# Opening of the CIN kernel: first-pair x copy in its own buffer, per-tile loads and semaphores for layer 0, W1 load split over two queues

A Trainium2 kernel in raw Bass, reviewed for correctness before it was run.

## The reference

~~~python
import numpy as np
import jax
import jax.numpy as jnp
def _softmax(x, axis=-1):
    return jax.nn.softmax(x, axis=axis)
def _gelu(x):
    return jax.nn.gelu(x, approximate=True)
def _silu(x):
    return jax.nn.silu(x)
def _sigmoid(x):
    return jax.nn.sigmoid(x)
def _layernorm(x, axis=-1, eps=1e-05):
    m = jnp.mean(x, axis=axis, keepdims=True)
    v = jnp.var(x, axis=axis, keepdims=True)
    return (x - m) / jnp.sqrt(v + eps)
def _scatter_add(tgt, idx, src, axis=0):
    return tgt.at[idx].add(src)
def _segment_sum(src, seg, n):
    return jax.ops.segment_sum(src, seg, n)
kernel_name = 'mk_rec_standalone_d1_rec_r8_f6c60e'
def setup_inputs(seed: int=0):
    np.random.seed(seed)
    _w = jnp.asarray
    def _rec_inputs():
        import jax
        import jax.numpy as jnp
        _rk = jax.random.key(seed)
        r_x = -0.000520686 + 1.00062 * jax.random.normal(jax.random.fold_in(_rk, 1), (512, 32, 32), jnp.float32)
        return r_x
    r_x = _rec_inputs()
    def _L0_rec_setup():
        import jax, jax.numpy as jnp
        import numpy as np
        def _cin(x, Ws, bs):
            B, F, D = x.shape
            h = x
            directs = []
            n_layers = len(Ws)
            for i, (W, b) in enumerate(zip(Ws, bs)):
                O = W.shape[0]
                H = h.shape[1]
                z = jnp.einsum('bhd,bmd,ohm->bod', h, x, W.reshape(O, H, F))
                z = jax.nn.relu(z + b[None, :, None])
                if i < n_layers - 1:
                    half = O // 2
                    h, direct = (z[:, :half, :], z[:, half:, :])
                else:
                    direct = z
                directs.append(direct)
            out = jnp.concatenate(directs, axis=1)
            return jnp.sum(out, axis=-1)
        key = jax.random.key(seed)
        ks = jax.random.split(key, 4)
        B, F, D = (256, 32, 32)
        x = jax.random.normal(ks[0], (B, F, D), dtype=jnp.float32)
        W0 = jax.random.normal(ks[1], (128, 32 * F), dtype=jnp.float32) * 0.05
        W1 = jax.random.normal(ks[2], (128, 64 * F), dtype=jnp.float32) * 0.05
        W2 = jax.random.normal(ks[3], (1, 64 * F), dtype=jnp.float32) * 0.05
        return {'x': x, 'W0': W0, 'b0': jnp.zeros((128,), jnp.float32), 'W1': W1, 'b1': jnp.zeros((128,), jnp.float32), 'W2': W2, 'b2': jnp.zeros((1,), jnp.float32)}
    _L0_rec_all = _L0_rec_setup()
    _L0_rec_in = {k: v for k, v in _L0_rec_all.items() if k in ('W0', 'b0', 'W1', 'b1', 'W2', 'b2')}
    del _L0_rec_all
    return {'r_x': r_x, 'L0_rec_W0': _L0_rec_in['W0'], 'L0_rec_b0': _L0_rec_in['b0'], 'L0_rec_W1': _L0_rec_in['W1'], 'L0_rec_b1': _L0_rec_in['b1'], 'L0_rec_W2': _L0_rec_in['W2'], 'L0_rec_b2': _L0_rec_in['b2']}
def reference(r_x, L0_rec_W0, L0_rec_b0, L0_rec_W1, L0_rec_b1, L0_rec_W2, L0_rec_b2):
    import jax
    import jax.numpy as jnp
    def _L0_rec_ref(x, W0, b0, W1, b1, W2, b2):
        import jax, jax.numpy as jnp
        import numpy as np
        def _cin(x, Ws, bs):
            B, F, D = x.shape
            h = x
            directs = []
            n_layers = len(Ws)
            for i, (W, b) in enumerate(zip(Ws, bs)):
                O = W.shape[0]
                H = h.shape[1]
                z = jnp.einsum('bhd,bmd,ohm->bod', h, x, W.reshape(O, H, F))
                z = jax.nn.relu(z + b[None, :, None])
                if i < n_layers - 1:
                    half = O // 2
                    h, direct = (z[:, :half, :], z[:, half:, :])
                else:
                    direct = z
                directs.append(direct)
            out = jnp.concatenate(directs, axis=1)
            return jnp.sum(out, axis=-1)
        return _cin(x, (W0, W1, W2), (b0, b1, b2))
    y = _L0_rec_ref(r_x, L0_rec_W0, L0_rec_b0, L0_rec_W1, L0_rec_b1, L0_rec_W2, L0_rec_b2)
    return y
_drawn_inputs = setup_inputs
def setup_inputs(seed=0):
    import zlib
    import numpy as np
    out = dict(_drawn_inputs(seed))
    spreads = {'L0_rec_b0': (0.0, 0.1), 'L0_rec_b1': (0.0, 0.1)}
    factors = {}
    for name, (base, spread) in spreads.items():
        noise = np.random.default_rng([zlib.crc32(name.encode()), seed]).standard_normal(out[name].shape)
        drawn = base * np.exp(spread * noise) if base else spread * noise
        out[name] = jnp.asarray(drawn.astype(out[name].dtype))
    for name, factor in factors.items():
        out[name] = (out[name] * factor).astype(out[name].dtype)
    return out
~~~

## The kernel before

This version passed the check below.

~~~python
from contextlib import ExitStack
import concourse.bass as bass
from concourse import mybir
F32 = mybir.dt.float32
F32R = mybir.dt.float32r
BF16 = mybir.dt.bfloat16
ALU = mybir.AluOpType
ACT = mybir.ActivationFunctionType
AX_X = mybir.AxisListType.X
P = 128
FIELDS = 32
D = 32
CHUNK = 512
PAIR = 2 * CHUNK
HALF = 64
T0 = 5
T1 = 16
SLOTS = T0 + T1
SYM_ROWS = 16 * FIELDS + FIELDS // 2
PARTS = 3
RING = 7
AHEAD = 4
LO_ON_VECTOR = (1, 4, 7, 9, 14, 16, 19)
LO_LAG = 2
B_PAIR = PAIR // D
LAYER2_TILE = 5
BLOCKS = PAIR // P
Q = PAIR // 4
STACKED = T0 - 1
ROUND_AT = {6: 0, 9: 1, 12: 2}
REST_AT = {7: 0, 10: 1}
DIRECT0_AT = 18
H2_AT, DIRECT1_AT = 3, 4
def count_lo(k, on_vector, first=0):
    return sum((s in LO_ON_VECTOR) == on_vector for s in range(first, k + 1))
class Slot:
    def __init__(self, i, k, last=False):
        first = T0 if last else 0
        self.k, self.i = k, i
        self.layer1 = k >= T0
        self.pair = i if self.layer1 else i + 1
        self.tile = k - T0 if self.layer1 else k
        self.before = T0 + SLOTS * i + (k - first)
        self.done = self.before + 1
        self.ring = (T0 + (SLOTS * i if last else 0) + k - first) % RING
        if self.layer1 and self.tile < 2:
            self.spread_free = None if isinstance(i, int) and i == 0 else self.before - 1 - (T0 - first)
        else:
            self.spread_free = self.before - 1
        self.on_vector = k in LO_ON_VECTOR
        self.stacked = k == STACKED
        self.lo = (count_lo(T0 - 1, self.on_vector) + count_lo(SLOTS - 1, self.on_vector) * i
                   + count_lo(k, self.on_vector, first))
class FirstSlot(Slot):
    def __init__(self, k):
        self.k, self.layer1, self.pair, self.tile = k, False, 0, k
        self.before, self.done = k, k + 1
        self.ring = k % RING
        self.on_vector = k in LO_ON_VECTOR
        self.stacked = k == STACKED
        self.lo = count_lo(k, self.on_vector)
def cin_kernel(nc, x, x_wrapped, x_cols, w0_straight, w0_mirrored, b0, w1, b1, w2, b2, sel, ident, pick_b, out):
    n_cols = x.shape[1]
    pairs = n_cols // PAIR
    last = pairs - 1
    q_cols = n_cols // 4
    samples = n_cols // D
    with ExitStack() as ctx:
        def sb(name, shape, dt=F32):
            return ctx.enter_context(nc.sbuf_tensor(name, shape, dt))
        def psum(name, shape):
            return ctx.enter_context(nc.psum_tensor(name, shape, F32))
        def sem(name):
            return ctx.enter_context(nc.semaphore(name))
        w0a = sb("w0a", [P, T0, P])
        w0b = sb("w0b", [P, T0, P])
        w1s = sb("w1s", [P, T1, P])
        w0_hi = sb("w0_hi", [P, T0, P], F32R)
        w0_lo = sb("w0_lo", [P, STACKED, P], F32R)
        w1_hi = sb("w1_hi", [P, T1, P], F32R)
        w1_lo = sb("w1_lo", [P, T1, P], F32R)
        w2s = sb("w2s", [HALF, FIELDS])
        b0s = sb("b0s", [P, 1])
        b1s = sb("b1s", [P, 1])
        b2s = sb("b2s", [P, 1])
        sels = sb("sels", [PARTS * FIELDS, T1, P], BF16)
        idents = sb("idents", [P, P])
        pick_bs = sb("pick_bs", [P, 4])
        xq = sb("xq", [P, Q])
        xq_parts = sb("xq_parts", [P, PARTS, Q], BF16)
        x_rest = sb("x_rest", [PARTS * FIELDS, PAIR])
        xp = sb("xp", [PARTS * FIELDS, PAIR], BF16)
        x4 = sb("x4", [P, PAIR])
        x_shifted = sb("x_shifted", [P, T0, PAIR])
        xt = sb("xt", [P, n_cols // P * FIELDS])
        prod = sb("prod", [P, RING, PAIR])
        hi = sb("hi", [P, RING, PAIR], F32R)
        lo = sb("lo", [P, RING, PAIR], F32R)
        h1 = sb("h1", [P, PAIR])
        h2 = sb("h2", [HALF, PAIR])
        direct = sb("direct", [P, PAIR])
        sums = sb("sums", [P, samples + B_PAIR])
        v = sb("v", [P, BLOCKS * FIELDS])
        z2_in = sb("z2_in", [P, BLOCKS * pairs])
        z2 = sb("z2", [P, BLOCKS * pairs])
        res = sb("res", [P, 4, P + 1])
        xe = psum("xe", [P, 2, 2, CHUNK])
        acc0 = psum("acc0", [P, 2, CHUNK])
        acc1 = psum("acc1", [P, 2, CHUNK])
        parts_dram = nc.dram_tensor("parts_scratch", (P, PARTS, q_cols), BF16, kind="Internal").ap()
        w0_loaded = sem("w0_loaded")
        w1_loaded = sem("w1_loaded")
        small_loaded = sem("small_loaded")
        sel_loaded = sem("sel_loaded")
        final_loaded = sem("final_loaded")
        w0_summed = sem("w0_summed")
        w_hi_ready = sem("w_hi_ready")
        w_lo_ready = sem("w_lo_ready")
        first_part_ready = sem("first_part_ready")
        first_rest_ready = sem("first_rest_ready")
        xq_loaded = sem("xq_loaded")
        part_ready = sem("part_ready")
        rest_ready = sem("rest_ready")
        parts_stored = sem("parts_stored")
        xp_loaded = sem("xp_loaded")
        layer0_loaded = sem("layer0_loaded")
        xt_loaded = sem("xt_loaded")
        xe_ready = sem("xe_ready")
        prod_ready = sem("prod_ready")
        hi_ready = sem("hi_ready")
        lo_vector_ready = sem("lo_vector_ready")
        lo_pool_ready = sem("lo_pool_ready")
        slot_done = sem("slot_done")
        h1_ready = sem("h1_ready")
        direct0_ready = sem("direct0_ready")
        direct1_ready = sem("direct1_ready")
        h2_ready = sem("h2_ready")
        direct_summed = sem("direct_summed")
        u_ready = sem("u_ready")
        v_ready = sem("v_ready")
        z2_summed = sem("z2_summed")
        z2_ready = sem("z2_ready")
        turned = sem("turned")
        z2_final = sem("z2_final")
        res_ready = sem("res_ready")
        stored = sem("stored")
        block = ctx.enter_context(nc.Block())
        x_q = x.rearrange("m (q j i) -> j m q i", j=4, i=Q)
        parts_q = parts_dram.rearrange("(j m) r n -> r m j n", j=4)
        layer0_dmas = 1 + 4 + 1
        x4_source = bass.AP(x.tensor, 0, [[0, 4], [n_cols, FIELDS], [1, n_cols]])
        last_source = bass.AP(x_wrapped.tensor, FIELDS // 2 * n_cols, [[0, 4], [n_cols, FIELDS], [1, n_cols]])
        @block.sync
        def _(sp):
            def load_xq(q):
                sp.dma_start(xq[:, :], x_q[:, :, bass.ds(q, 1), :]).then_inc(xq_loaded, 16)
            def load_parts(q):
                sp.wait_ge(parts_stored, 16 * q)
                sp.wait_ge(xe_ready, T1 * q)
                for r in range(PARTS):
                    sp.dma_start(xp[r * FIELDS:(r + 1) * FIELDS, :].rearrange("p (j i) -> p j i", i=Q),
                                 parts_q[r][:, :, bass.ds(q * Q, Q)]).then_inc(xp_loaded, 16)
            def load_layer0(q):
                cols = bass.ds(q * PAIR, PAIR)
                sp.dma_start(x4[:, :], x4_source[:, :, cols]).then_inc(layer0_loaded, 16)
                for j in range(4):
                    rows = slice(j * FIELDS, (j + 1) * FIELDS)
                    for_tiles = bass.AP(x_wrapped.tensor, j * n_cols, [[n_cols, FIELDS], [4 * n_cols, STACKED], [1, n_cols]])
                    sp.dma_start(x_shifted[rows, 0:STACKED, :], for_tiles[:, :, cols]).then_inc(layer0_loaded, 16)
                sp.dma_start(x_shifted[:, STACKED, :], last_source[:, :, cols]).then_inc(layer0_loaded, 16)
            def refill(q):
                sp.wait_ge(prod_ready, T0 + SLOTS * (q - 2) + T0)
                load_layer0(q)
                sp.wait_ge(part_ready, PARTS * (q - 1))
                load_xq(q)
                load_parts(q - 1)
            load_layer0(0)
            load_xq(1)
            sp.dma_start(b1s[:, :], b1).then_inc(small_loaded, 16)
            sp.dma_start(w2s[:, :], w2.rearrange("a (h m) -> (a h) m", m=FIELDS)).then_inc(small_loaded, 16)
            sp.dma_start(b2s[:, :], b2).then_inc(small_loaded, 16)
            sp.wait_ge(prod_ready, T0)
            sp.wait_ge(first_rest_ready, 1)
            load_layer0(1)
            sp.dma_start(xt[:, :], x_cols).then_inc(xt_loaded, 16)
            sp.dma_start(idents[:, :], ident).then_inc(final_loaded, 16)
            sp.dma_start(pick_bs[:, :], pick_b).then_inc(final_loaded, 16)
            with sp.Fori(2, pairs) as q:
                refill(q)
            load_parts(last)
            sp.wait_ge(res_ready, 3)
            sp.dma_start(out.rearrange("(q r) c -> q r c", r=4), res[:, :, :]).then_inc(stored, 16)
            sp.wait_ge(stored, 16)
        @block.tensor
        def _(pe):
            def spread(slot):
                if slot.tile == 0:
                    if isinstance(slot.pair, int) and slot.pair == 0:
                        pe.wait_ge(first_part_ready, 4)
                    else:
                        pe.wait_ge(xp_loaded, 16 * PARTS * slot.pair)
                if slot.spread_free is not None:
                    pe.wait_ge(prod_ready, slot.spread_free)
                for c in range(2):
                    mm = pe.matmul(xe[:, slot.tile % 2, c, :], sels[:, slot.tile, :], xp[:, c * CHUNK:(c + 1) * CHUNK],
                                   start=True, stop=True)
                mm.then_inc(xe_ready, 1)
            def contract(slot, c):
                acc = acc1 if slot.layer1 else acc0
                w_hi, w_lo, tiles = (w1_hi, w1_lo, T1) if slot.layer1 else (w0_hi, w0_lo, T0)
                cols = slice(c * CHUNK, (c + 1) * CHUNK)
                if c == 0:
                    pe.wait_ge(hi_ready, slot.done)
                    if slot.stacked:
                        pe.wait_ge(lo_vector_ready if slot.on_vector else lo_pool_ready, slot.lo)
                first, final = slot.tile == 0, slot.tile == tiles - 1
                if slot.stacked:
                    mm = pe.matmul(acc[:, c, :], w_hi[:, slot.tile, :], hi[:, slot.ring, cols], start=False, stop=True)
                    if c == 1:
                        mm.then_inc(slot_done, 1)
                    return
                pe.matmul(acc[:, c, :], w_hi[:, slot.tile, :], hi[:, slot.ring, cols], start=first, stop=False)
                pe.matmul(acc[:, c, :], w_lo[:, slot.tile, :], hi[:, slot.ring, cols], start=False, stop=False)
                if c == 0:
                    pe.wait_ge(lo_vector_ready if slot.on_vector else lo_pool_ready, slot.lo)
                mm = pe.matmul(acc[:, c, :], w_hi[:, slot.tile, :], lo[:, slot.ring, cols], start=False, stop=final)
                if c == 1:
                    mm.then_inc(slot_done, 1)
            def layer2(i, place, free):
                pe.wait_ge(prod_ready, free)
                pe.wait_ge(h2_ready, i + 1)
                for a in range(BLOCKS):
                    mm = pe.matmul(xe[:, place, 0, a * FIELDS:(a + 1) * FIELDS], h2[:, a * P:(a + 1) * P], w2s[:, :],
                                   start=True, stop=True)
                mm.then_inc(u_ready, 1)
            def turn(half, summed):
                pe.wait_ge(direct_summed, summed)
                rows = slice(half * HALF, (half + 1) * HALF)
                for r in range(4):
                    start = half * B_PAIR + r
                    mm = pe.transpose((acc0, acc1)[half][:, 0, r * HALF:(r + 1) * HALF],
                                      sums[rows, start:start + samples - 3:4], idents[rows, rows])
                mm.then_inc(turned, 1)
            def body(i, is_first=False, is_last=False, before_last=False):
                first_k = T0 if is_last else 0
                slots = [Slot(i, k, is_last) for k in range(first_k, SLOTS)]
                after = [] if is_last else [Slot(i + 1, k, before_last) for k in range(T0 if before_last else 0, SLOTS)]
                ahead = slots[AHEAD:] + after[:AHEAD]
                for n, slot in enumerate(slots):
                    if slot.k == 0:
                        pe.wait_ge(h1_ready, 2 * (i + 1))
                        pe.wait_ge(direct0_ready, i + 1)
                    if slot.k == T0 and not is_first:
                        pe.wait_ge(direct1_ready, i)
                        pe.wait_ge(h2_ready, i)
                    if is_last and slot.k == SLOTS - 1:
                        turn(0, pairs)
                    if n < len(ahead) and ahead[n].layer1:
                        if slot.layer1 and slot.tile == LAYER2_TILE + 1 and not is_first:
                            pe.wait_ge(v_ready, i)
                        spread(ahead[n])
                    for c in range(2):
                        contract(slot, c)
                    if slot.layer1 and slot.tile == LAYER2_TILE and not is_first:
                        layer2(i - 1, (slot.tile + 1 + AHEAD) % 2, slot.done + AHEAD - 1)
            pe.wait_ge(w_hi_ready, 1)
            pe.wait_ge(w_lo_ready, 2)
            opening = [FirstSlot(k) for k in range(T0)]
            for slot in opening:
                for c in range(2):
                    contract(slot, c)
            pe.wait_ge(w_hi_ready, 3)
            pe.wait_ge(w_lo_ready, 4)
            pe.wait_ge(sel_loaded, 16)
            body(0, is_first=True)
            with pe.Fori(1, last - 1) as i:
                body(i)
            body(last - 1, before_last=True)
            pe.wait_ge(final_loaded, 32)
            body(last, is_last=True)
            layer2(last, 0, T0 + SLOTS * last + T1)
            turn(1, pairs + 1)
            pe.wait_ge(z2_ready, 1)
            pe.matmul(xe[:, 1, 0, 0:4], z2[:, :], pick_bs[:, :], start=True, stop=True).then_inc(z2_final, 1)
        @block.vector
        def _(dve):
            def take_off(step, q):
                dve.wait_ge(part_ready, PARTS * (q - 1) + step + 1)
                dve.tensor_tensor(xq[:, :], xq[:, :], xq_parts[:, step, :], ALU.subtract).then_inc(rest_ready, 1)
            def multiply(slot):
                if not isinstance(slot.done, int) or slot.done > RING:
                    dve.wait_ge(slot_done, slot.done - RING)
                if slot.layer1:
                    dve.wait_ge(xe_ready, T1 * slot.pair + slot.tile + 1)
                    spread = xe[:, slot.tile % 2, :, :].rearrange("p c n -> p (c n)")
                    dve.tensor_tensor(prod[:, slot.ring, :], spread, h1[:, :], ALU.mult).then_inc(prod_ready, 1)
                else:
                    dve.tensor_tensor(prod[:, slot.ring, :], x_shifted[:, slot.tile, :], x4[:, :],
                                      ALU.mult).then_inc(prod_ready, 1)
            def make_lo(slot):
                dve.wait_ge(hi_ready, slot.done)
                rows = slice(2 * FIELDS, 3 * FIELDS) if slot.stacked else slice(0, P)
                to = hi if slot.stacked else lo
                dve.tensor_tensor(to[rows, slot.ring, :], prod[rows, slot.ring, :], hi[rows, slot.ring, :].bitcast(F32),
                                  ALU.subtract).then_inc(lo_vector_ready, 1)
            def slots_of(slots, after):
                for n, slot in enumerate(slots):
                    multiply(slot)
                    if n >= LO_LAG and slots[n - LO_LAG].on_vector:
                        make_lo(slots[n - LO_LAG])
                    after(slot)
                for slot in slots[-LO_LAG:]:
                    if slot.on_vector:
                        make_lo(slot)
            def sum_direct(i, rows):
                dve.tensor_reduce(sums[rows, bass.ds(i * B_PAIR, B_PAIR)],
                                  direct[rows, :].rearrange("p (b d) -> p b d", d=D), AX_X, ALU.add).then_inc(direct_summed, 1)
            def layer2(i, place):
                dve.wait_ge(u_ready, i + 1)
                dve.tensor_tensor(v[:, :], xe[:, place, 0, 0:BLOCKS * FIELDS],
                                  xt[:, bass.ds(i * (BLOCKS * FIELDS), BLOCKS * FIELDS)], ALU.mult).then_inc(v_ready, 1)
                dve.wait_ge(v_ready, i + 1)
                dve.tensor_reduce(z2_in[:, bass.ds(i * BLOCKS, BLOCKS)], v[:, :].rearrange("p (a m) -> p a m", m=FIELDS),
                                  AX_X, ALU.add).then_inc(z2_summed, 1)
            def body(i, is_first=False, is_last=False):
                def after(slot):
                    if slot.k == T0 - 1:
                        dve.wait_ge(h1_ready, 2 * (i + 1))
                    if not is_last and slot.k in REST_AT:
                        take_off(REST_AT[slot.k], i + 1)
                    if slot.layer1 and slot.tile == LAYER2_TILE + AHEAD:
                        dve.wait_ge(direct0_ready, i + 1)
                        if not is_first:
                            dve.wait_ge(direct1_ready, i)
                        sum_direct(i, slice(0, HALF) if is_first else slice(0, P))
                        if not is_first:
                            layer2(i - 1, (slot.tile + 1) % 2)
                if is_last:
                    dve.wait_ge(h1_ready, 2 * (i + 1))
                else:
                    dve.wait_ge(layer0_loaded, 16 * layer0_dmas * (i + 2))
                slots_of([Slot(i, k, is_last) for k in range(T0 if is_last else 0, SLOTS)], after)
            def after_first(slot):
                if slot.k == 1:
                    dve.wait_ge(w0_loaded, 32)
                    dve.tensor_tensor(w0a[:, :, :], w0a[:, :, :], w0b[:, :, :], ALU.add).then_inc(w0_summed, 1)
                if slot.k == 2:
                    dve.wait_ge(first_part_ready, 1)
                    dve.tensor_tensor(x_rest[:, :], x4[0:PARTS * FIELDS, :], xp[:, :], ALU.subtract).then_inc(first_rest_ready, 1)
                if slot.k == 3:
                    dve.wait_ge(w_hi_ready, 1)
                    dve.tensor_tensor(w0_lo[:, :, :], w0a[:, 0:STACKED, :], w0_hi[:, 0:STACKED, :].bitcast(F32),
                                      ALU.subtract).then_inc(w_lo_ready, 1)
                    mid = slice(FIELDS, 2 * FIELDS)
                    dve.tensor_tensor(w0_hi[mid, STACKED, :], w0a[mid, STACKED, :], w0_hi[mid, STACKED, :].bitcast(F32),
                                      ALU.subtract).then_inc(w_lo_ready, 1)
            dve.wait_ge(layer0_loaded, 16 * layer0_dmas)
            slots_of([FirstSlot(k) for k in range(T0)], after_first)
            third = slice(2 * FIELDS, 3 * FIELDS)
            dve.wait_ge(first_part_ready, 2)
            dve.tensor_tensor(x_rest[third, :], x_rest[third, :], xp[third, :], ALU.subtract).then_inc(first_rest_ready, 1)
            body(0, is_first=True)
            dve.wait_ge(xt_loaded, 16)
            with dve.Fori(1, last) as i:
                body(i)
            body(last, is_last=True)
            dve.wait_ge(direct1_ready, pairs)
            sum_direct(pairs, slice(HALF, P))
            layer2(last, 0)
            dve.wait_ge(turned, 2)
            dve.tensor_copy(res[:, :, HALF:P], acc1[:, 0, 0:4 * HALF].rearrange("p (r a) -> p r a", a=HALF)).then_inc(res_ready, 1)
            dve.wait_ge(z2_final, 1)
            dve.tensor_copy(res[:, :, P:P + 1], xe[:, 1, 0, 0:4].rearrange("p (r a) -> p r a", a=1)).then_inc(res_ready, 1)
        @block.gpsimd
        def _(pool):
            def slots_of(slots):
                for slot in slots:
                    if not slot.on_vector:
                        pool.wait_ge(hi_ready, slot.done)
                        pool.tensor_tensor(lo[:, slot.ring, :], prod[:, slot.ring, :], hi[:, slot.ring, :].bitcast(F32),
                                           ALU.subtract).then_inc(lo_pool_ready, 1)
            slots_of([FirstSlot(k) for k in range(T0)])
            for half in range(2):
                tiles = slice(half * T1 // 2, (half + 1) * T1 // 2)
                pool.wait_ge(w_hi_ready, 2 + half)
                pool.tensor_tensor(w1_lo[:, tiles, :], w1s[:, tiles, :], w1_hi[:, tiles, :].bitcast(F32),
                                   ALU.subtract).then_inc(w_lo_ready, 1)
            with pool.Fori(0, last) as i:
                slots_of([Slot(i, k) for k in range(SLOTS)])
            slots_of([Slot(last, k, True) for k in range(T0, SLOTS)])
        @block.scalar
        def _(act):
            act.dma_start(w0a[:, :, :], w0_straight).then_inc(w0_loaded, 16)
            act.dma_start(w0b[:, :, :], w0_mirrored).then_inc(w0_loaded, 16)
            act.dma_start(sels[:, :, :], sel).then_inc(sel_loaded, 16)
            act.dma_start(w1s[:, :, :], w1).then_inc(w1_loaded, 16)
            act.dma_start(b0s[:, :], b0).then_inc(small_loaded, 16)
            def part(step, q):
                if step:
                    act.wait_ge(rest_ready, 2 * (q - 1) + step)
                else:
                    act.wait_ge(xq_loaded, 16 * q)
                    if not isinstance(q, int) or q > 1:
                        act.wait_ge(parts_stored, 16 * (q - 1))
                act.activation(xq_parts[:, step, :], xq[:, :], ACT.Copy).then_inc(part_ready, 1)
            def store_parts(q):
                act.wait_ge(part_ready, PARTS * q)
                act.dma_start(parts_dram[:, :, bass.ds(q * Q, Q)], xq_parts[:, :, :]).then_inc(parts_stored, 16)
            def make_hi(slot):
                act.wait_ge(prod_ready, slot.done)
                act.activation(hi[:, slot.ring, :], prod[:, slot.ring, :], ACT.Copy).then_inc(hi_ready, 1)
            def leave_hidden0(i, half, is_first=False):
                if half == 0 and not is_first:
                    act.wait_ge(prod_ready, T0 + SLOTS * i)
                act.activation(h1[half * HALF:(half + 1) * HALF, :], acc0[0:HALF, :, :].rearrange("p c n -> p (c n)"),
                               ACT.Relu, bias=b0s[0:HALF, :]).then_inc(h1_ready, 1)
            def leave_direct0(i, done):
                act.wait_ge(slot_done, done)
                if not isinstance(i, int) or i > 0:
                    act.wait_ge(direct_summed, i)
                act.activation(direct[0:HALF, :], acc0[HALF:P, :, :].rearrange("p c n -> p (c n)"), ACT.Relu,
                               bias=b0s[HALF:P, :]).then_inc(direct0_ready, 1)
            def leave_hidden1(i, done):
                act.wait_ge(slot_done, done)
                act.activation(h2[:, :], acc1[0:HALF, :, :].rearrange("p c n -> p (c n)"), ACT.Relu,
                               bias=b1s[0:HALF, :]).then_inc(h2_ready, 1)
            def leave_direct1(i):
                act.wait_ge(direct_summed, i + 1)
                act.activation(direct[HALF:P, :], acc1[HALF:P, :, :].rearrange("p c n -> p (c n)"), ACT.Relu,
                               bias=b1s[HALF:P, :]).then_inc(direct1_ready, 1)
            def body(i, is_first=False, is_last=False):
                first_k = T0 if is_last else 0
                if is_first or is_last:
                    leave_hidden0(i, 0, is_first)
                    leave_hidden0(i, 1, is_first)
                for slot in [Slot(i, k, is_last) for k in range(first_k, SLOTS)]:
                    make_hi(slot)
                    if not (is_first or is_last) and slot.k < 2:
                        leave_hidden0(i, slot.k)
                    if not is_first and slot.k == (T0 if is_last else H2_AT):
                        leave_hidden1(i - 1, T0 + SLOTS * i)
                    if not is_first and slot.k == (T0 + 1 if is_last else DIRECT1_AT):
                        leave_direct1(i - 1)
                    if not is_last:
                        if slot.k in ROUND_AT:
                            part(ROUND_AT[slot.k], i + 1)
                            if ROUND_AT[slot.k] == PARTS - 1:
                                store_parts(i + 1)
                        if slot.k == DIRECT0_AT:
                            leave_direct0(i + 1, T0 + SLOTS * i + T0)
            second, third = slice(FIELDS, 2 * FIELDS), slice(2 * FIELDS, PARTS * FIELDS)
            act.wait_ge(layer0_loaded, 16 * layer0_dmas)
            act.activation(xp[:, :], x4[0:PARTS * FIELDS, :], ACT.Copy).then_inc(first_part_ready, 1)
            make_hi(FirstSlot(0))
            act.wait_ge(w0_summed, 1)
            act.activation(w0_hi[:, :, :], w0a[:, :, :], ACT.Copy).then_inc(w_hi_ready, 1)
            make_hi(FirstSlot(1))
            make_hi(FirstSlot(2))
            act.wait_ge(first_rest_ready, 1)
            act.activation(xp[third, :], x_rest[third, :], ACT.Copy).then_inc(first_part_ready, 1)
            make_hi(FirstSlot(3))
            act.activation(xp[second, :], x_rest[second, :], ACT.Copy).then_inc(first_part_ready, 1)
            make_hi(FirstSlot(4))
            act.wait_ge(first_rest_ready, 2)
            act.activation(xp[third, :], x_rest[third, :], ACT.Copy).then_inc(first_part_ready, 1)
            act.wait_ge(w1_loaded, 16)
            for half in range(2):
                tiles = slice(half * T1 // 2, (half + 1) * T1 // 2)
                act.activation(w1_hi[:, tiles, :], w1s[:, tiles, :], ACT.Copy).then_inc(w_hi_ready, 1)
            act.wait_ge(small_loaded, 16 * 4)
            leave_direct0(0, T0)
            body(0, is_first=True)
            with act.Fori(1, last) as i:
                body(i)
            body(last, is_last=True)
            act.wait_ge(turned, 1)
            act.activation(res[:, :, 0:HALF], acc0[:, 0, 0:4 * HALF].rearrange("p (r a) -> p r a", a=HALF),
                           ACT.Copy).then_inc(res_ready, 1)
            leave_hidden1(last, T0 + SLOTS * last + T1)
            leave_direct1(last)
            act.wait_ge(z2_summed, pairs)
            act.activation(z2[:, :], z2_in[:, :], ACT.Relu, bias=b2s[:, :]).then_inc(z2_ready, 1)
def kernel(r_x, L0_rec_W0, L0_rec_b0, L0_rec_W1, L0_rec_b1, L0_rec_W2, L0_rec_b2):
    import numpy as np
    import ml_dtypes
    import concourse.bacc as bacc
    from concourse.bass_utils import run_bass_kernel_spmd
    samples, fields, d = r_x.shape
    x = np.ascontiguousarray(np.asarray(r_x).transpose(1, 0, 2)).reshape(fields, samples * d)
    x_cols = np.ascontiguousarray(x.reshape(fields, -1, P).transpose(2, 1, 0)).reshape(P, -1)
    w0 = np.asarray(L0_rec_W0).reshape(P, fields, fields)
    straight = np.zeros((P, T0, P), w0.dtype)
    mirrored = np.zeros((P, T0, P), w0.dtype)
    for s in range(17):
        m = np.arange(fields if s < 16 else fields // 2)
        for copy in range(3 if s == 16 else 1):
            rows = (s % 4 + copy) * fields + m
            straight[rows, s // 4] = w0[:, m, (m + s) % fields].T
            if s:
                mirrored[rows, s // 4] = w0[:, (m + s) % fields, m].T
    w1 = np.asarray(L0_rec_W1).reshape(P, HALF, T1, 2).transpose(3, 1, 2, 0)
    w1 = np.ascontiguousarray(w1).reshape(P, T1, P)
    sel = np.zeros((PARTS, fields, T1, P), np.float32)
    for t in range(T1):
        for half in range(2):
            sel[:, 2 * t + half, t, half * HALF:(half + 1) * HALF] = 1
    sel = sel.reshape(PARTS * fields, T1, P).astype(ml_dtypes.bfloat16)
    ident = np.eye(P, dtype=np.float32)
    pick_b = np.repeat(np.eye(4, dtype=np.float32), d, axis=0)
    arrays = {
        "x": x, "x_wrapped": np.concatenate([x, x[:fields // 2]]), "x_cols": x_cols, "w0_straight": straight, "w0_mirrored": mirrored,
        "b0": np.asarray(L0_rec_b0).reshape(P, 1), "w1": w1, "b1": np.asarray(L0_rec_b1).reshape(P, 1),
        "w2": np.asarray(L0_rec_W2), "b2": np.ascontiguousarray(np.broadcast_to(np.asarray(L0_rec_b2).reshape(1, 1), (P, 1))),
        "sel": sel, "ident": ident, "pick_b": pick_b,
    }
    nc = bacc.Bacc("TRN2", target_bir_lowering=False, num_devices=1)
    ins = {n: nc.dram_tensor(f"in_{n}", v.shape, mybir.dt.from_np(v.dtype), kind="ExternalInput").ap()
           for n, v in arrays.items()}
    out = nc.dram_tensor("out_0", (samples, P + 1), F32, kind="ExternalOutput").ap()
    cin_kernel(nc, *ins.values(), out)
    r = run_bass_kernel_spmd(nc, [{f"in_{n}": v for n, v in arrays.items()}], core_ids=[0])
    return r.results[0]["out_0"]
~~~

## The change

The change aims to shorten the start of the kernel. The first pair's four-fold copy of x goes into its own buffer `x4_first`, so the copy for pair 1 can be fetched into `x4` early. The shifted copies are loaded tile by tile, each with its own semaphore, so the first product can start after one tile and each tile can be refilled as soon as its product is done. W1 is loaded in two halves on two queues, and each half is rounded when it lands.

~~~diff
--- before.py
+++ after.py
@@ -89,8 +89,9 @@
         xq = sb("xq", [P, Q])
         xq_parts = sb("xq_parts", [P, PARTS, Q], BF16)
         x_rest = sb("x_rest", [PARTS * FIELDS, PAIR])
         xp = sb("xp", [PARTS * FIELDS, PAIR], BF16)
+        x4_first = sb("x4_first", [P, PAIR])
         x4 = sb("x4", [P, PAIR])
         x_shifted = sb("x_shifted", [P, T0, PAIR])
         xt = sb("xt", [P, n_cols // P * FIELDS])
         prod = sb("prod", [P, RING, PAIR])
@@ -108,9 +109,9 @@
         acc0 = psum("acc0", [P, 2, CHUNK])
         acc1 = psum("acc1", [P, 2, CHUNK])
         parts_dram = nc.dram_tensor("parts_scratch", (P, PARTS, q_cols), BF16, kind="Internal").ap()
         w0_loaded = sem("w0_loaded")
-        w1_loaded = sem("w1_loaded")
+        w1_loaded = [sem(f"w1_loaded{half}") for half in range(2)]
         small_loaded = sem("small_loaded")
         sel_loaded = sem("sel_loaded")
         final_loaded = sem("final_loaded")
         w0_summed = sem("w0_summed")
@@ -122,9 +123,10 @@
         part_ready = sem("part_ready")
         rest_ready = sem("rest_ready")
         parts_stored = sem("parts_stored")
         xp_loaded = sem("xp_loaded")
-        layer0_loaded = sem("layer0_loaded")
+        x4_loaded = sem("x4_loaded")
+        x_shifted_loaded = [sem(f"x_shifted_loaded{t}") for t in range(T0)]
         xt_loaded = sem("xt_loaded")
         xe_ready = sem("xe_ready")
         prod_ready = sem("prod_ready")
         hi_ready = sem("hi_ready")
@@ -146,11 +148,11 @@
         stored = sem("stored")
         block = ctx.enter_context(nc.Block())
         x_q = x.rearrange("m (q j i) -> j m q i", j=4, i=Q)
         parts_q = parts_dram.rearrange("(j m) r n -> r m j n", j=4)
-        layer0_dmas = 1 + 4 + 1
         x4_source = bass.AP(x.tensor, 0, [[0, 4], [n_cols, FIELDS], [1, n_cols]])
-        last_source = bass.AP(x_wrapped.tensor, FIELDS // 2 * n_cols, [[0, 4], [n_cols, FIELDS], [1, n_cols]])
+        shifted_source = [bass.AP(x_wrapped.tensor, 4 * t * n_cols, [[0 if t == STACKED else n_cols, 4], [n_cols, FIELDS], [1, n_cols]])
+                          for t in range(T0)]
         @block.sync
         def _(sp):
             def load_xq(q):
                 sp.dma_start(xq[:, :], x_q[:, :, bass.ds(q, 1), :]).then_inc(xq_loaded, 16)
@@ -159,30 +161,32 @@
                 sp.wait_ge(xe_ready, T1 * q)
                 for r in range(PARTS):
                     sp.dma_start(xp[r * FIELDS:(r + 1) * FIELDS, :].rearrange("p (j i) -> p j i", i=Q),
                                  parts_q[r][:, :, bass.ds(q * Q, Q)]).then_inc(xp_loaded, 16)
-            def load_layer0(q):
-                cols = bass.ds(q * PAIR, PAIR)
-                sp.dma_start(x4[:, :], x4_source[:, :, cols]).then_inc(layer0_loaded, 16)
-                for j in range(4):
-                    rows = slice(j * FIELDS, (j + 1) * FIELDS)
-                    for_tiles = bass.AP(x_wrapped.tensor, j * n_cols, [[n_cols, FIELDS], [4 * n_cols, STACKED], [1, n_cols]])
-                    sp.dma_start(x_shifted[rows, 0:STACKED, :], for_tiles[:, :, cols]).then_inc(layer0_loaded, 16)
-                sp.dma_start(x_shifted[:, STACKED, :], last_source[:, :, cols]).then_inc(layer0_loaded, 16)
+            def load_x4(to, q):
+                sp.dma_start(to[:, :], x4_source[:, :, bass.ds(q * PAIR, PAIR)]).then_inc(x4_loaded, 16)
+            def load_shifted(t, q):
+                sp.dma_start(x_shifted[:, t, :], shifted_source[t][:, :, bass.ds(q * PAIR, PAIR)]).then_inc(x_shifted_loaded[t], 16)
             def refill(q):
                 sp.wait_ge(prod_ready, T0 + SLOTS * (q - 2) + T0)
-                load_layer0(q)
+                load_x4(x4, q)
+                for t in range(T0):
+                    load_shifted(t, q)
                 sp.wait_ge(part_ready, PARTS * (q - 1))
                 load_xq(q)
                 load_parts(q - 1)
-            load_layer0(0)
+            load_x4(x4_first, 0)
+            for t in range(T0):
+                load_shifted(t, 0)
+            sp.dma_start(w1s[:, T1 // 2:, :], w1[:, T1 // 2:, :]).then_inc(w1_loaded[1], 16)
+            load_x4(x4, 1)
             load_xq(1)
             sp.dma_start(b1s[:, :], b1).then_inc(small_loaded, 16)
             sp.dma_start(w2s[:, :], w2.rearrange("a (h m) -> (a h) m", m=FIELDS)).then_inc(small_loaded, 16)
             sp.dma_start(b2s[:, :], b2).then_inc(small_loaded, 16)
-            sp.wait_ge(prod_ready, T0)
-            sp.wait_ge(first_rest_ready, 1)
-            load_layer0(1)
+            for t in range(T0):
+                sp.wait_ge(prod_ready, t + 1)
+                load_shifted(t, 1)
             sp.dma_start(xt[:, :], x_cols).then_inc(xt_loaded, 16)
             sp.dma_start(idents[:, :], ident).then_inc(final_loaded, 16)
             sp.dma_start(pick_bs[:, :], pick_b).then_inc(final_loaded, 16)
             with sp.Fori(2, pairs) as q:
@@ -294,9 +298,11 @@
                     dve.wait_ge(xe_ready, T1 * slot.pair + slot.tile + 1)
                     spread = xe[:, slot.tile % 2, :, :].rearrange("p c n -> p (c n)")
                     dve.tensor_tensor(prod[:, slot.ring, :], spread, h1[:, :], ALU.mult).then_inc(prod_ready, 1)
                 else:
-                    dve.tensor_tensor(prod[:, slot.ring, :], x_shifted[:, slot.tile, :], x4[:, :],
+                    dve.wait_ge(x_shifted_loaded[slot.tile], 16 * (slot.pair + 1))
+                    fields = x4_first if isinstance(slot, FirstSlot) else x4
+                    dve.tensor_tensor(prod[:, slot.ring, :], x_shifted[:, slot.tile, :], fields[:, :],
                                       ALU.mult).then_inc(prod_ready, 1)
             def make_lo(slot):
                 dve.wait_ge(hi_ready, slot.done)
                 rows = slice(2 * FIELDS, 3 * FIELDS) if slot.stacked else slice(0, P)
@@ -337,25 +343,25 @@
                             layer2(i - 1, (slot.tile + 1) % 2)
                 if is_last:
                     dve.wait_ge(h1_ready, 2 * (i + 1))
                 else:
-                    dve.wait_ge(layer0_loaded, 16 * layer0_dmas * (i + 2))
+                    dve.wait_ge(x4_loaded, 16 * (i + 2))
                 slots_of([Slot(i, k, is_last) for k in range(T0 if is_last else 0, SLOTS)], after)
             def after_first(slot):
                 if slot.k == 1:
                     dve.wait_ge(w0_loaded, 32)
                     dve.tensor_tensor(w0a[:, :, :], w0a[:, :, :], w0b[:, :, :], ALU.add).then_inc(w0_summed, 1)
                 if slot.k == 2:
                     dve.wait_ge(first_part_ready, 1)
-                    dve.tensor_tensor(x_rest[:, :], x4[0:PARTS * FIELDS, :], xp[:, :], ALU.subtract).then_inc(first_rest_ready, 1)
+                    dve.tensor_tensor(x_rest[:, :], x4_first[0:PARTS * FIELDS, :], xp[:, :], ALU.subtract).then_inc(first_rest_ready, 1)
                 if slot.k == 3:
                     dve.wait_ge(w_hi_ready, 1)
                     dve.tensor_tensor(w0_lo[:, :, :], w0a[:, 0:STACKED, :], w0_hi[:, 0:STACKED, :].bitcast(F32),
                                       ALU.subtract).then_inc(w_lo_ready, 1)
                     mid = slice(FIELDS, 2 * FIELDS)
                     dve.tensor_tensor(w0_hi[mid, STACKED, :], w0a[mid, STACKED, :], w0_hi[mid, STACKED, :].bitcast(F32),
                                       ALU.subtract).then_inc(w_lo_ready, 1)
-            dve.wait_ge(layer0_loaded, 16 * layer0_dmas)
+            dve.wait_ge(x4_loaded, 16)
             slots_of([FirstSlot(k) for k in range(T0)], after_first)
             third = slice(2 * FIELDS, 3 * FIELDS)
             dve.wait_ge(first_part_ready, 2)
             dve.tensor_tensor(x_rest[third, :], x_rest[third, :], xp[third, :], ALU.subtract).then_inc(first_rest_ready, 1)
@@ -391,10 +397,10 @@
         @block.scalar
         def _(act):
             act.dma_start(w0a[:, :, :], w0_straight).then_inc(w0_loaded, 16)
             act.dma_start(w0b[:, :, :], w0_mirrored).then_inc(w0_loaded, 16)
+            act.dma_start(w1s[:, :T1 // 2, :], w1[:, :T1 // 2, :]).then_inc(w1_loaded[0], 16)
             act.dma_start(sels[:, :, :], sel).then_inc(sel_loaded, 16)
-            act.dma_start(w1s[:, :, :], w1).then_inc(w1_loaded, 16)
             act.dma_start(b0s[:, :], b0).then_inc(small_loaded, 16)
             def part(step, q):
                 if step:
                     act.wait_ge(rest_ready, 2 * (q - 1) + step)
@@ -448,10 +454,10 @@
                                 store_parts(i + 1)
                         if slot.k == DIRECT0_AT:
                             leave_direct0(i + 1, T0 + SLOTS * i + T0)
             second, third = slice(FIELDS, 2 * FIELDS), slice(2 * FIELDS, PARTS * FIELDS)
-            act.wait_ge(layer0_loaded, 16 * layer0_dmas)
-            act.activation(xp[:, :], x4[0:PARTS * FIELDS, :], ACT.Copy).then_inc(first_part_ready, 1)
+            act.wait_ge(x4_loaded, 16)
+            act.activation(xp[:, :], x4_first[0:PARTS * FIELDS, :], ACT.Copy).then_inc(first_part_ready, 1)
             make_hi(FirstSlot(0))
             act.wait_ge(w0_summed, 1)
             act.activation(w0_hi[:, :, :], w0a[:, :, :], ACT.Copy).then_inc(w_hi_ready, 1)
             make_hi(FirstSlot(1))
@@ -462,10 +468,10 @@
             act.activation(xp[second, :], x_rest[second, :], ACT.Copy).then_inc(first_part_ready, 1)
             make_hi(FirstSlot(4))
             act.wait_ge(first_rest_ready, 2)
             act.activation(xp[third, :], x_rest[third, :], ACT.Copy).then_inc(first_part_ready, 1)
-            act.wait_ge(w1_loaded, 16)
             for half in range(2):
+                act.wait_ge(w1_loaded[half], 16)
                 tiles = slice(half * T1 // 2, (half + 1) * T1 // 2)
                 act.activation(w1_hi[:, tiles, :], w1s[:, tiles, :], ACT.Copy).then_inc(w_hi_ready, 1)
             act.wait_ge(small_loaded, 16 * 4)
             leave_direct0(0, T0)
~~~

## The check

The check is the build for the chip, then a run in the instruction-level simulator with its race detector on. The run must end, and the outputs must be finite and agree with the reference within bounds. The ways it can end:

A. it passes
B. a data race: two accesses to the same memory (SBUF, PSUM or DRAM) that nothing orders, a PSUM bank conflict among them
C. a semaphore race: a wait that different increments can meet, or an increment or clear that is not ordered with a wait and can change what the wait sees
D. deadlock or hang: instructions wait on each other for ever, whether the build finds the cycle, the simulator stops, or the run times out
E. NaN or inf turns up in an output or on the way
F. wrong values: finite, but they differ from the reference by more than the check allows
G. a read of memory that was never written or still holds another tile's data, or an access out of bounds
H. the build refuses the kernel: no space, an operand or instruction that the hardware rules do not allow, or a check of the builder such as low-precision accumulation
I. the chip stops the program with an error

## The review, before the run

**Sizes.** With `n_cols` = 16384, `pairs` = 16 and `PAIR` = 1024, the SBUF tensors came to about 193,300 bytes per partition. `x4_first` adds 4096, giving about 197,400. The Trainium skill's SBUF page leaves about 208 KiB (212,992 bytes) usable on trn2, so this fits. There are about 42 semaphores against the 256 on the core, of which some are reserved.

**Source patterns.** `shifted_source[t]` starts at row 4t and reads row 4t + j + m. That equals the old `for_tiles` rows, with a maximum of 46 out of 48. For tile 4 it starts at row 16 with step 0 over the copies, as `last_source` did. Safe.

**`x_shifted`.** Only `multiply` reads it. The pair 1 load of tile t waits on `sp.wait_ge(prod_ready, t + 1)`, which follows FirstSlot t's read. `refill(q)` waits for `T0 + SLOTS * (q - 2) + T0`; at q = 2 this is 10, the `done` of the last layer 0 slot in `body(0)`. The DVE waits for `16 * (slot.pair + 1)` on each tile's own semaphore. Each load of a tile starts only after the DVE has passed the previous wait, so one DMA is in flight per semaphore. Pairs 0 to 15 give 16 loads, and the largest wait is 256. Safe.

**`x4` and `x4_first` as memory.** `x4_first` is written once, so dropping `sp.wait_ge(first_rest_ready, 1)` is harmless. `x4` has no reader before `body(0)`. That body waits for 32, the total of both opening loads. Later refills are held by `prod_ready`. Safe.

**W1.** The halves have separate semaphores, and ACT waits on each before rounding it. Pool reads `w1s` after `w_hi_ready` reaches 2 and then 3, so it is ordered through ACT. Pool's `w_lo_ready` increments still follow the DVE's two, through `act.wait_ge(first_rest_ready, 2)`. Safe.

**Deadlock.** The SP opening loads need no wait. The later waits on `prod_ready` 1 to 5 need only DVE and ACT work fed by loads already issued. No cycle was found. The arithmetic is unchanged.

**`x4_loaded` as a count: the least trusted place.** SP issues `load_x4(x4_first, 0)`, five shifted loads, half of W1, and then `load_x4(x4, 1)`. There is no wait between the two x4 loads, and both add 16 to `x4_loaded`. The DVE opens with `dve.wait_ge(x4_loaded, 16)` and ACT with `act.wait_ge(x4_loaded, 16)`. Both then read `x4_first`.

A total of 16 does not identify the first load. The Trainium skill's DMA page says each participating engine posts its own +1, that completion is not FIFO per issuing engine, and that two DMAs in flight sharing one semaphore can pass a wait meant for the first. For example, 15 increments from load 0 plus one from load 1 make 16 while one engine's eight partitions of `x4_first` are still missing. The transfers queued between the two loads make this unlikely in time, but they order nothing.

The old code avoided this. It waited for all six DMAs of a group (96), and it held the next group behind `prod_ready` and `first_rest_ready`. The other semaphores here still follow that rule: `small_loaded`, `w0_loaded` and `final_loaded` are awaited at their full totals, and `xp_loaded` at whole groups held apart by `xe_ready`. `x4_loaded` is the only one awaited at a partial total with a second DMA outstanding.

A detector that treats DMA completions as unordered will report that different increments can meet the wait for 16. The kernel passes only if the detector takes one queue's DMAs as completing in order. A separate semaphore for `x4_first` would close the gap.

Chances: A 26%, B 5%, C 61%, D 2%, E 1%, F 1%, G 1%, H 3%, I 0%.

Forecast: C

## The result

The version failed with a semaphore race.

~~~text
SemaphoreRace: SP (I-59) increments semaphore 116:x4_loaded from 16 to 32 and is not ordered after DVE (I-1185)'s wait for it >= 16, which can be met by SP (I-52) (incremented it to 16) and also by this update: on hardware the wait may pass after either.
~~~

## The repair

A later version passed the same check. Against the failing version:

~~~diff
--- before.py
+++ after.py
@@ -21,6 +21,7 @@
 RING = 7
 AHEAD = 4
 LO_ON_VECTOR = (1, 4, 7, 9, 14, 16, 19)
+FIRST_LO_ON_VECTOR = (1, 3, 4)
 LO_LAG = 2
 B_PAIR = PAIR // D
 LAYER2_TILE = 5
@@ -31,8 +32,8 @@
 REST_AT = {7: 0, 10: 1}
 DIRECT0_AT = 18
 H2_AT, DIRECT1_AT = 3, 4
-def count_lo(k, on_vector, first=0):
-    return sum((s in LO_ON_VECTOR) == on_vector for s in range(first, k + 1))
+def count_lo(k, on_vector, first=0, vector_slots=LO_ON_VECTOR):
+    return sum((s in vector_slots) == on_vector for s in range(first, k + 1))
 class Slot:
     def __init__(self, i, k, last=False):
         first = T0 if last else 0
@@ -49,16 +50,16 @@
             self.spread_free = self.before - 1
         self.on_vector = k in LO_ON_VECTOR
         self.stacked = k == STACKED
-        self.lo = (count_lo(T0 - 1, self.on_vector) + count_lo(SLOTS - 1, self.on_vector) * i
+        self.lo = (count_lo(T0 - 1, self.on_vector, 0, FIRST_LO_ON_VECTOR) + count_lo(SLOTS - 1, self.on_vector) * i
                    + count_lo(k, self.on_vector, first))
 class FirstSlot(Slot):
     def __init__(self, k):
         self.k, self.layer1, self.pair, self.tile = k, False, 0, k
         self.before, self.done = k, k + 1
         self.ring = k % RING
-        self.on_vector = k in LO_ON_VECTOR
+        self.on_vector = k in FIRST_LO_ON_VECTOR
         self.stacked = k == STACKED
-        self.lo = count_lo(k, self.on_vector)
+        self.lo = count_lo(k, self.on_vector, 0, FIRST_LO_ON_VECTOR)
 def cin_kernel(nc, x, x_wrapped, x_cols, w0_straight, w0_mirrored, b0, w1, b1, w2, b2, sel, ident, pick_b, out):
     n_cols = x.shape[1]
     pairs = n_cols // PAIR
@@ -124,6 +125,7 @@
         rest_ready = sem("rest_ready")
         parts_stored = sem("parts_stored")
         xp_loaded = sem("xp_loaded")
+        x4_first_loaded = sem("x4_first_loaded")
         x4_loaded = sem("x4_loaded")
         x_shifted_loaded = [sem(f"x_shifted_loaded{t}") for t in range(T0)]
         xt_loaded = sem("xt_loaded")
@@ -162,23 +164,23 @@
                 for r in range(PARTS):
                     sp.dma_start(xp[r * FIELDS:(r + 1) * FIELDS, :].rearrange("p (j i) -> p j i", i=Q),
                                  parts_q[r][:, :, bass.ds(q * Q, Q)]).then_inc(xp_loaded, 16)
-            def load_x4(to, q):
-                sp.dma_start(to[:, :], x4_source[:, :, bass.ds(q * PAIR, PAIR)]).then_inc(x4_loaded, 16)
+            def load_x4(q):
+                sp.dma_start(x4[:, :], x4_source[:, :, bass.ds(q * PAIR, PAIR)]).then_inc(x4_loaded, 16)
             def load_shifted(t, q):
                 sp.dma_start(x_shifted[:, t, :], shifted_source[t][:, :, bass.ds(q * PAIR, PAIR)]).then_inc(x_shifted_loaded[t], 16)
             def refill(q):
                 sp.wait_ge(prod_ready, T0 + SLOTS * (q - 2) + T0)
-                load_x4(x4, q)
+                load_x4(q)
                 for t in range(T0):
                     load_shifted(t, q)
                 sp.wait_ge(part_ready, PARTS * (q - 1))
                 load_xq(q)
                 load_parts(q - 1)
-            load_x4(x4_first, 0)
+            sp.dma_start(x4_first[:, :], x4_source[:, :, 0:PAIR]).then_inc(x4_first_loaded, 16)
             for t in range(T0):
                 load_shifted(t, 0)
             sp.dma_start(w1s[:, T1 // 2:, :], w1[:, T1 // 2:, :]).then_inc(w1_loaded[1], 16)
-            load_x4(x4, 1)
+            load_x4(1)
             load_xq(1)
             sp.dma_start(b1s[:, :], b1).then_inc(small_loaded, 16)
             sp.dma_start(w2s[:, :], w2.rearrange("a (h m) -> (a h) m", m=FIELDS)).then_inc(small_loaded, 16)
@@ -344,27 +346,32 @@
                 if is_last:
                     dve.wait_ge(h1_ready, 2 * (i + 1))
                 else:
-                    dve.wait_ge(x4_loaded, 16 * (i + 2))
+                    dve.wait_ge(x4_loaded, 16 * (i + 1))
                 slots_of([Slot(i, k, is_last) for k in range(T0 if is_last else 0, SLOTS)], after)
             def after_first(slot):
-                if slot.k == 1:
+                if slot.k == 0:
                     dve.wait_ge(w0_loaded, 32)
                     dve.tensor_tensor(w0a[:, :, :], w0a[:, :, :], w0b[:, :, :], ALU.add).then_inc(w0_summed, 1)
-                if slot.k == 2:
+                if slot.k == 1:
                     dve.wait_ge(first_part_ready, 1)
                     dve.tensor_tensor(x_rest[:, :], x4_first[0:PARTS * FIELDS, :], xp[:, :], ALU.subtract).then_inc(first_rest_ready, 1)
-                if slot.k == 3:
+                if slot.k == 2:
                     dve.wait_ge(w_hi_ready, 1)
                     dve.tensor_tensor(w0_lo[:, :, :], w0a[:, 0:STACKED, :], w0_hi[:, 0:STACKED, :].bitcast(F32),
                                       ALU.subtract).then_inc(w_lo_ready, 1)
                     mid = slice(FIELDS, 2 * FIELDS)
                     dve.tensor_tensor(w0_hi[mid, STACKED, :], w0a[mid, STACKED, :], w0_hi[mid, STACKED, :].bitcast(F32),
                                       ALU.subtract).then_inc(w_lo_ready, 1)
-            dve.wait_ge(x4_loaded, 16)
+            dve.wait_ge(x4_first_loaded, 16)
             slots_of([FirstSlot(k) for k in range(T0)], after_first)
             third = slice(2 * FIELDS, 3 * FIELDS)
             dve.wait_ge(first_part_ready, 2)
             dve.tensor_tensor(x_rest[third, :], x_rest[third, :], xp[third, :], ALU.subtract).then_inc(first_rest_ready, 1)
+            for half in range(2):
+                tiles = slice(half * T1 // 2, (half + 1) * T1 // 2)
+                dve.wait_ge(w_hi_ready, 2 + half)
+                dve.tensor_tensor(w1_lo[:, tiles, :], w1s[:, tiles, :], w1_hi[:, tiles, :].bitcast(F32),
+                                  ALU.subtract).then_inc(w_lo_ready, 1)
             body(0, is_first=True)
             dve.wait_ge(xt_loaded, 16)
             with dve.Fori(1, last) as i:
@@ -386,11 +393,6 @@
                         pool.tensor_tensor(lo[:, slot.ring, :], prod[:, slot.ring, :], hi[:, slot.ring, :].bitcast(F32),
                                            ALU.subtract).then_inc(lo_pool_ready, 1)
             slots_of([FirstSlot(k) for k in range(T0)])
-            for half in range(2):
-                tiles = slice(half * T1 // 2, (half + 1) * T1 // 2)
-                pool.wait_ge(w_hi_ready, 2 + half)
-                pool.tensor_tensor(w1_lo[:, tiles, :], w1s[:, tiles, :], w1_hi[:, tiles, :].bitcast(F32),
-                                   ALU.subtract).then_inc(w_lo_ready, 1)
             with pool.Fori(0, last) as i:
                 slots_of([Slot(i, k) for k in range(SLOTS)])
             slots_of([Slot(last, k, True) for k in range(T0, SLOTS)])
@@ -398,9 +400,6 @@
         def _(act):
             act.dma_start(w0a[:, :, :], w0_straight).then_inc(w0_loaded, 16)
             act.dma_start(w0b[:, :, :], w0_mirrored).then_inc(w0_loaded, 16)
-            act.dma_start(w1s[:, :T1 // 2, :], w1[:, :T1 // 2, :]).then_inc(w1_loaded[0], 16)
-            act.dma_start(sels[:, :, :], sel).then_inc(sel_loaded, 16)
-            act.dma_start(b0s[:, :], b0).then_inc(small_loaded, 16)
             def part(step, q):
                 if step:
                     act.wait_ge(rest_ready, 2 * (q - 1) + step)
@@ -455,11 +454,14 @@
                         if slot.k == DIRECT0_AT:
                             leave_direct0(i + 1, T0 + SLOTS * i + T0)
             second, third = slice(FIELDS, 2 * FIELDS), slice(2 * FIELDS, PARTS * FIELDS)
-            act.wait_ge(x4_loaded, 16)
+            act.wait_ge(x4_first_loaded, 16)
             act.activation(xp[:, :], x4_first[0:PARTS * FIELDS, :], ACT.Copy).then_inc(first_part_ready, 1)
             make_hi(FirstSlot(0))
             act.wait_ge(w0_summed, 1)
             act.activation(w0_hi[:, :, :], w0a[:, :, :], ACT.Copy).then_inc(w_hi_ready, 1)
+            act.dma_start(w1s[:, :T1 // 2, :], w1[:, :T1 // 2, :]).then_inc(w1_loaded[0], 16)
+            act.dma_start(sels[:, :, :], sel).then_inc(sel_loaded, 16)
+            act.dma_start(b0s[:, :], b0).then_inc(small_loaded, 16)
             make_hi(FirstSlot(1))
             make_hi(FirstSlot(2))
             act.wait_ge(first_rest_ready, 1)
~~~

## Which parts matter

Each of these was run through the same check:

- only the part of the repair at lines 24 to 35 (from `LO_LAG = 2`) of the failing version: failed with a semaphore race, as before
- the repair without its part at lines 363 to 393 (from `dve.wait_ge(x4_loaded, 16)`) of the failing version: passed the check
- the repair without its part at lines 401 to 463 (from `act.dma_start(w1s[:, :T1 // 2, :], w1[:, :T1 // 2, :]).then_inc(w1_loa`) of the failing version: passed the check

## Why

**The fault.** Two loads add to one semaphore, and both are in flight when the first total is awaited. On SP the new order is:

- `load_x4(x4_first, 0)`
- five `load_shifted(t, 0)`
- `sp.dma_start(w1s[:, T1 // 2:, :], w1[:, T1 // 2:, :])`
- `load_x4(x4, 1)`

Both x4 loads end in `.then_inc(x4_loaded, 16)`, and no SP wait stands between them. Counted from I-52, five shifted loads and one W1 load lie between, so the second x4 load falls on I-59. These are the two updates in the message.

The DVE opens with `dve.wait_ge(x4_loaded, 16)` and then reads `x4_first`. I-52 brings the count to 16 and I-59 brings it from 16 to 32. Nothing makes SP issue I-59 after that wait has passed. The wait is for a sum, and increments of either load can supply it. That is the message's "can be met by SP (I-52) (incremented it to 16) and also by this update". ACT's `act.wait_ge(x4_loaded, 16)` has the same form, but the tool names only the DVE's.

The version before the change kept the groups apart. Its consumers waited for all six DMAs of a group, and SP held the next group behind `sp.wait_ge(prod_ready, T0)` and `sp.wait_ge(first_rest_ready, 1)`. Giving pair 0 its own buffer removed the memory reason for holding pair 1's x4 load back. The shared semaphore was a second reason, and it remained.

**What removes it.** The opening load gets its own counter: `sp.dma_start(x4_first[:, :], x4_source[:, :, 0:PAIR]).then_inc(x4_first_loaded, 16)`. `x4_loaded` then counts only loads into `x4`. Its first 16 can come only from `load_x4(1)`. The next increment comes in `refill(2)`, behind `prod_ready` of 10, which the DVE reaches after its wait in `body(0)`. The wait in `body` drops from `16 * (i + 2)` to `16 * (i + 1)` because pair 0 no longer counts.

In the full repair the DVE and ACT both wait on `x4_first_loaded`. Each wait then names the load it needs, so this is a cure and not a silencing.

**What the runs of parts decide.**

- The part with `LO_LAG = 2` alone fails as before. It adds the constant `FIRST_LO_ON_VECTOR` and a default argument to `count_lo`; without the changes to `Slot` and `FirstSlot` nothing uses either, so the program is the same.
- The repair passes without lines 363 to 393. The DVE then keeps `dve.wait_ge(x4_loaded, 16)`, and W1's low parts stay on Pool.
- The repair passes without lines 401 to 463. ACT then keeps `act.wait_ge(x4_loaded, 16)`, and its DMAs stay at the top.

So neither consumer's new wait was needed for a pass while the other's was kept. Of the parts that touch an x4 semaphore, both passing runs keep the separate semaphore on SP and the new count in `body`. In each, the old wait had become one that only `load_x4(1)` could meet, a later DMA on the same queue. Moving the W1 low parts to the DVE and moving ACT's loads have no part in the race. The reordered steps in `after_first` and the use of `FIRST_LO_ON_VECTOR` in the slots were not tested alone and touch no x4 semaphore.

**Not settled.** In the run without lines 401 to 463, ACT reads `x4_first` behind a wait on a later load only, and the check accepted that. Which rule it used is not shown. Leaving out both consumer changes together, and the semaphore change alone with its waits, were not run.

## On a chip

Harm on a chip is plausible, though no chip run is shown. By the Trainium skill's DMA page, a leading broadcast of four copies, as in `x4_source`, confines an SP DMA to at most four engines, and the sequencer adds the remaining 12 of 16 at once; if the instruction carries that pattern as written, issuing both loads gives 24 before any data need have landed. ACT could then round unlanded bytes of `x4_first` into `xp`, since it has no other wait, while the DVE's first product also waits on `x_shifted_loaded[0]`.

## The review in hindsight

The forecast was right, for the reason the tool gave. The deciding step was to set "There is no wait between the two x4 loads, and both add 16 to `x4_loaded`" against the waits for 16, instead of stopping once the buffers were found safe.

Two details were weak. The example "15 increments from load 0 plus one from load 1" with "eight partitions" missing assumes sixteen engines without looking at the pattern. `x4_source` begins with `[0, 4]`, which, if carried as written, allows at most four engines, so by the counting rule each load adds at least 12 at issue.

For the same reason "unlikely in time" was unfounded: 12 + 12 passes 16 as soon as both loads are issued, whatever data is queued between them.

The review also made a pass depend on whether the detector takes one queue's DMAs as completing in order. The run without lines 401 to 463 accepted a read behind a later DMA of the same queue, yet the shared count was refused. Order of data and ambiguity of a count are separate questions.

## What to carry to other kernels

When a load is given its own buffer so that the next one can be issued early, check the semaphore as well as the memory. Then recount every later threshold, as the change from `16 * (i + 2)` to `16 * (i + 1)` does here.
